# A change to a kernel

A Trainium2 kernel in raw Bass. Each change is traced through the code before it is run; then its result is given, and at the end why.

## The inputs

The reference program's inputs, by name, type and shape:

~~~text
L0_attn_hidden_states: float32 [2, 2048, 256]
L0_attn_Wq: float32 [256, 256]
L0_attn_bq: float32 [256]
L0_attn_Wqa: float32 [256, 16]
L0_attn_bqa: float32 [16]
L0_attn_Wk: float32 [256, 256]
L0_attn_bk: float32 [256]
L0_attn_Wka: float32 [256, 16]
L0_attn_bka: float32 [16]
L0_attn_Wt: float32 [256, 256]
L0_attn_bt: float32 [256]
L0_ffn_norm_weight: float32 [256]
L0_ffn_router_w: float32 [8, 256]
L0_ffn_sw1: float32 [256, 1024]
L0_ffn_sb1: float32 [1024]
L0_ffn_sw2: float32 [1024, 256]
L0_ffn_sb2: float32 [256]
L0_ffn_ew1: float32 [8, 256, 1024]
L0_ffn_eb1: float32 [8, 1024]
L0_ffn_ew2: float32 [8, 1024, 256]
L0_ffn_eb2: float32 [8, 256]
~~~

## The kernel

This version passes the check below. Parts that the changes do not touch are left out, as marked.

~~~python
from contextlib import ExitStack
import numpy as np
import concourse.bass as bass
from concourse import mybir
ALU = mybir.AluOpType
ACT = mybir.ActivationFunctionType
F32 = mybir.dt.float32
F32R = mybir.dt.float32r
BF16 = mybir.dt.bfloat16
I32 = mybir.dt.int32
U32 = mybir.dt.uint32
X = mybir.AxisListType.X
P = 128
D, KD = 256, 2
H, MH = 1024, 8
E = 8
NH = 16
B, S = 2, 2048
T = B * S
NT = T // P
# ... lines 21 to 23 left out
ZGRP = [(0, 8), (8, 16), (16, 24), (24, 32)]
ROWS = {"S": 4, "A": 4, "B": 2, "C": 1}
# ... lines 26 to 30 left out
SH = NT // 4
SA = 5
SZ = SH - SA
# ... lines 34 to 36 left out
PAIRS = 8
# ... lines 38 to 51 left out
C_ROW = C_TILE + NP
C_HILO = C_ROW + 1
C_ALL = C_HILO + 1
A_WQT = 0
# ... lines 56 to 65 left out
def build(nc, x, consts, attn, norm, bt, wpack, b1pack, b2pack, out):
    with ExitStack() as ctx:
        def sb(name, shape, dt=F32):
            return ctx.enter_context(nc.sbuf_tensor(name, shape, dt))
        def ps(name, shape):
            return ctx.enter_context(nc.psum_tensor(name, shape, F32))
        def sem(name):
            return ctx.enter_context(nc.semaphore(name))
        zs = nc.dram_tensor("token_in", [T, D], F32).ap()
        ys = nc.dram_tensor("token_out", [2 * T, D], F32).ap()
# ... lines 76 to 81 stand in the diff
        zscale = sb("zscale", [P, NT])
        dred = sb("dred", [P, B, KD])
        pq = sb("pq", [P, B, KD])
        pk = sb("pk", [P, B, KD])
        small = sb("small", [P, B, 8])
        mrow = sb("mrow", [1, B, 32])
        top = sb("top", [P, 8, NT])
        posm = sb("posm", [P, E, NT])
        sel = posm[:].rearrange("p e t -> p (e t)")[:, 0:P]
        own = posm[:].rearrange("p e t -> p (e t)")[:, P:P + 32]
        dtmp = posm[:].rearrange("p e t -> p (e t)")[:, P + 32:P + 32 + B * KD * NH].rearrange("p (b k h) -> p b k h", b=B, k=KD)
# ... lines 93 to 105 left out
        src = sb("src", [P, CW], U32)
        raw = sb("raw", [P, 2, W2])
        with ExitStack() as routing:
            routing.enter_context(nc.sbuf_tensor("two_slots", [P, 2, 2, W2], F32))
            unit_hot = [routing.enter_context(nc.sbuf_tensor(f"unit_hot{i}", [P, PAIRS, CW], BF16)) for i in range(2)]
            value_hot = [routing.enter_context(nc.sbuf_tensor(f"value_hot{i}", [P, PAIRS, 2, CW], BF16)) for i in range(2)]
            ones_hot = routing.enter_context(nc.sbuf_tensor("ones_hot", [P, NT * E], BF16))
            tri_hot = routing.enter_context(nc.sbuf_tensor("tri_hot", [P, 2, P], BF16))
# ... lines 114 to 127 stand in the diff
        pr, pr2, ra, oh1, oh2, oh = (route[:, i, :].rearrange("p (t e) -> p t e", e=E) for i in range(6))
        tot, inc = (route[:, i, :].rearrange("p (e t) -> p e t", e=E) for i in (6, 7))
        thr = route[:, 2, :].rearrange("p (e m) -> p e m", e=E)
        bcmp = flat[:, 0:(SLOTS + NBT + 2 * NCT) * E].rearrange("p (n e) -> p n e", e=E)
        late = flat[:, 4 * NT * E:]
        place = late[:, 0:2 * NP].rearrange("p (s n) -> p s n", s=2)
        part = late[:, 2 * NP:4 * NP].bitcast(U32).rearrange("p (s n) -> p s n", s=2)
        found = late[:, 4 * NP:4 * NP + 3 * CW].rearrange("p (s c) -> p s c", s=3)
        yo = flat[:, 0:4 * D].rearrange("p (r d) -> p r d", r=4)
        with ExitStack() as early:
            z_sb = early.enter_context(nc.sbuf_tensor("z_sb", [P, NT, D], F32))
            att = early.enter_context(nc.sbuf_tensor("att", [P, A_ALL], F32))
            cpair = early.enter_context(nc.sbuf_tensor("cpair", [2, B, D], F32R))
            one2 = early.enter_context(nc.sbuf_tensor("one2", [2, P], F32R))
            stats = early.enter_context(nc.sbuf_tensor("stats", [P, NT, 6], F32))
            ssum, sdif, sm2, mean, var, vare, rstd, nmr = (
                early.enter_context(nc.sbuf_tensor(name, [P, NT], F32))
                for name in ("ssum", "sdif", "sm2", "mean", "var", "vare", "rstd", "nmr"))
            gk = early.enter_context(nc.sbuf_tensor("gk", [P, KD, B, 32], F32))
            pool_sb = early.enter_context(nc.sbuf_tensor("pool_sb", [P, B, KD, NH], F32))
# ... lines 148 to 152 left out
        ring = [xT[:, r].rearrange("p k n -> p (k n)").rearrange("p (k t d) -> p k t d", k=2, t=2) for r in range(RING)]
        psT = ps("psT", [P, 2, 512])
        psU = ps("psU", [P, 4, 512])
# ... lines 156 to 163 left out
        wqT = att[:, A_WQT:A_WQT + KD * D].rearrange("p (k n) -> p k n", k=KD)
# ... lines 165 to 177 left out
        bk_ = spare[:, 1, 896:1024].rearrange("p (b k h) -> p b k h", b=B, k=KD)
# ... lines 179 to 190 left out
        first_loaded = [sem(f"first_loaded{t}") for t in range(2 * CH)]
        x_loaded = [sem(f"x_loaded{c}") for c in range(NC)]
        cst_loaded, table_loaded, att_loaded, fold_loaded = sem("cst_loaded"), sem("table_loaded"), sem("att_loaded"), sem("fold_loaded")
        nw_loaded, bt_loaded, rw_ready = sem("nw_loaded"), sem("bt_loaded"), sem("rw_ready")
        raw_loaded = [sem("raw_loaded0"), sem("raw_loaded1")]
        b1_loaded, b2_loaded = [sem("b1_loaded0"), sem("b1_loaded1")], [sem("b2_loaded0"), sem("b2_loaded1")]
        w_hi = [sem("w1_hi"), sem("w2_hi")]
        w_lo = [sem("w1_lo"), sem("w2_lo")]
        xhi_ready, xlo_ready = sem("xhi_ready"), sem("xlo_ready")
        hhi_ready, hlo_ready, rank_read = sem("hhi_ready"), sem("hlo_ready"), sem("rank_read")
        xin_loaded = [sem("xin_loaded0"), sem("xin_loaded1")]
        z_stored = [sem(f"z_stored{i}") for i in range(4)]
        unit_hot_ready, lane_hot_ready, value_hot_ready = sem("unit_hot_ready"), sem("lane_hot_ready"), sem("value_hot_ready")
        found_ps = sem("found_ps")
        y_stored = [sem(f"y_stored{r}") for r in range(4)]
        idx_ready = sem("idx_ready")
        bias_loaded = sem("bias_loaded")
        half_added, bias_added = sem("half_added"), sem("bias_added")
        dve_step, pool_step = sem("dve_step"), sem("pool_step")
        var_ready, rstd_ready, fill_ready = sem("var_ready"), sem("rstd_ready"), sem("fill_ready")
        nmr_ready, xn_even, xn_odd = sem("nmr_ready"), sem("xn_even"), sem("xn_odd")
        xnT_ps, xnT_ready = sem("xnT_ps"), sem("xnT_ready")
        fold_ps, aq_ready = sem("fold_ps"), sem("aq_ready")
        def by_batch(name):
            return [sem(f"{name}{b}") for b in range(B)]
        score_ps, rowmax_ready, rowmaxT_ps = by_batch("score_ps"), by_batch("rowmax_ready"), by_batch("rowmaxT_ps")
        headmax_ready, max_ps, bias_ready = by_batch("headmax_ready"), by_batch("max_ps"), by_batch("bias_ready")
        prob_ready, probT_ps, probT_ready = by_batch("prob_ready"), by_batch("probT_ps"), by_batch("probT_ready")
        pooled_ps, rsum_ready, pooled_div = by_batch("pooled_ps"), by_batch("rsum_ready"), by_batch("pooled_div")
        pooledT_ps, pooled_sb, headed_ps = by_batch("pooledT_ps"), by_batch("pooled_sb"), by_batch("headed_ps")
# ... lines 221 to 226 stand in the diff
        logits_sb, lgT_ps = sem("logits_sb"), sem("lgT_ps")
        logits_ps, el_ready, onehot_ready = sem("logits_ps"), sem("el_ready"), sem("onehot_ready")
        rank_ps, routed = sem("rank_ps"), sem("routed")
        up_ps, hid_ready, down_done, out_done = sem("up_ps"), sem("hid_ready"), sem("down_done"), sem("out_done")
        blkT_ps = sem("blkT_ps")
        combined_half = sem("combined_half")
        token_rows = [sem(f"token_rows{r}") for r in range(RING)]
        combined, out_stored = sem("combined"), sem("out_stored")
# ... lines 235 to 242 left out
        use = [min(max(g - SA + 1, 0), SLOTS + 1) for g in range(NG)]
        nth = [kinds[:g].count(kinds[g]) for g in range(NG)]
        late_w1 = [g > 0 and kinds[g - 1] + kinds[g] == "CA" for g in range(NG)]
        slot_of = [nth[g] + {"A": 0, "B": NA, "C": NA + NBT}[kinds[g]] for g in range(SA, SA + SLOTS)]
        unit_of = [{"A": 4 * nth[g], "B": 4 * NA + 2 * nth[g], "C": 4 * NA + 2 * NBT + nth[g]}[kinds[g]]
# ... lines 248 to 253 left out
        block = ctx.enter_context(nc.Block())
        @block.sync
        def _(sp):
            def load_x(c):
                sp.dma_start(x_sb[:, c * CH:(c + 1) * CH, :],
                             x_rows[:, c * CH:(c + 1) * CH, :]).then_inc(x_loaded[c], 16)
            for t in range(2 * CH):
                sp.dma_start(x_sb[:, t:t + 1, :], x_rows[:, t:t + 1, :]).then_inc(first_loaded[t], 16)
# ... lines 262 to 287 left out
            for c in range(NC):
                sp.wait_ge(z_even, 2 * (c + 1))
                sp.wait_ge(z_odd, 2 * (c + 1))
                sp.dma_start(zs_rows[:, c * CH:(c + 1) * CH, :],
                             z_sb[:, c * CH:(c + 1) * CH, :]).then_inc(z_stored[c // 2], 16)
            def store_rows(n):
# ... lines 294 to 297 left out
                sp.dma_start(out_rows[:, t:t + 2, :], x_sb[:, t:t + 2, :]).then_inc(out_stored, 16)
# ... lines 299 to 333 left out
        def _(pool):
# ... lines 335 to 339 left out
            for i, (a, z) in enumerate(ZGRP):
                pool.wait_ge(var2_ready, i + 1)
                nc.gpsimd.tensor_tensor(zscale[:, a:z], vare[:, a:z], half[:, 0:z - a], ALU.pow).then_inc(zscale_ready, 1)
# ... lines 343 to 370 left out
        def _(pe):
            mm = nc.tensor.matmul
            def busy(bank, n):
                for _ in range(n):
                    mm(bank, ident, cst[:, 0:256], start=True, stop=True)
            def turn_rows(q):
# ... lines 377 to 381 left out
                if q >= 2:
                    pe.wait_ge(xnT_ready, q - 1)
                for tt in range(2):
                    for k in range(KD):
                        last = nc.tensor.transpose(psT[:, q % 2, k * 256 + tt * P:k * 256 + (tt + 1) * P],
                                                   z_sb[:, 2 * q + tt, k * P:(k + 1) * P], ident)
                last.then_inc(xnT_ps, 1)
            def fold_query():
                pe.wait_ge(fold_loaded, 16)
                for k in range(KD):
                    for n in range(KD):
                        mm(psD[:, 0, C_FOLD + k * P:C_FOLD + (k + 1) * P], wqT[:, n, k * P:(k + 1) * P], wide(wqa[:, n, :], 32),
                           start=(n == 0), stop=(n == KD - 1))
                for g in range(4):
                    for n in range(KD):
                        last = mm(psD[32 * g:32 * g + 32, 0, C_SB:C_SB + P], wqa[:, n, :],
                                  att[:, A_BQ + n:A_BQ + n + 1].to_broadcast([P, P]), start=(n == 0), stop=(n == KD - 1))
                last.then_inc(fold_ps, 1)
            def fold_key(b):
                pe.wait_ge(gk_ready[b], 1)
                for k in range(KD):
                    for n in range(KD):
                        mm(psD[:, b, C_FOLD + k * P:C_FOLD + (k + 1) * P], wkT[:, n, k * P:(k + 1) * P], wide(gk[:, n, b, :], 32),
                           start=(n == 0), stop=(n == KD - 1))
                for g in range(4):
                    for n in range(KD):
                        last = mm(psD[32 * g:32 * g + 32, b, C_SB:C_SB + P], gk[:, n, b, :],
                                  att[:, A_BK + n:A_BK + n + 1].to_broadcast([P, P]), start=(n == 0), stop=(n == KD - 1))
                last.then_inc(key_ps[b], 1)
            def score(b, r):
                if r == 0:
                    pe.wait_ge(aq_ready, 1)
                    pe.wait_ge(xnT_ready, (b + 1) * NT // 4)
                else:
                    pe.wait_ge(key_ready[b], 1)
                for k in range(KD):
                    for g in range(4):
                        n = 4 * b + g
                        last = mm(psU[32 * g:32 * g + 32, b, :], aq[:, k, :] if r == 0 else bk_[:, b, k, :],
                                  xT[:, n, k, :], start=(k == 0), stop=(k == KD - 1))
                last.then_inc(score_ps[b], 1)
# ... lines 423 to 425 left out
            def spread_max(b, r):
                pe.wait_ge(headmax_ready[b], r + 1)
                for g in range(4):
                    last = mm(psD[32 * g:32 * g + 32, b, C_MAX:C_MAX + P], mrow[0:1, b, :], ones[0:1, 0:P],
                              start=True, stop=True)
                last.then_inc(max_ps[b], 1)
            def turn_probs(b, r):
                pe.wait_ge(prob_ready[b], r + 1)
                for j in range(4):
                    last = nc.tensor.transpose(psU[:, 2 + b, j * P:(j + 1) * P], prob[:, b, j * P:(j + 1) * P], ident)
                last.then_inc(probT_ps[b], 1)
            def pool_rows(b, r):
                pe.wait_ge(probT_ready[b], r + 1)
                for j in range(4):
                    for g in range(4):
                        mm(psD[32 * g:32 * g + 32, b, C_POOL:C_POOL + D], eT[:, b, j, g, :],
                           z_sb[:, b * (S // P) + 4 * g + j, :], start=(j == 0), stop=(j == 3))
                mm(psD[:, b, C_SUM:C_SUM + P], sel, small[:, b, 5:6].to_broadcast([P, P]), start=True, stop=True).then_inc(pooled_ps[b], 1)
# ... lines 444 to 449 left out
            def project_pooled(b, r):
                pe.wait_ge(pooled_sb[b], r + 1)
                pe.wait_ge(att_loaded, 16)
                wmat = (wq, wk)[r]
                for n in range(KD):
                    for k in range(KD):
                        last = mm(psD[:, b, C_HEAD + n * P:C_HEAD + (n + 1) * P], wmat[:, k, n * P:(n + 1) * P],
                                  wide(pool_sb[:, b, k, :], NH), start=(k == 0), stop=(k == KD - 1))
                last.then_inc(headed_ps[b], 1)
            def mix(b):
# ... lines 460 to 471 stand in the diff
                    pe.wait_ge(x1_ready, before[-1] + 1)
                b = 2 * q // (NT // B)
# ... lines 474 to 484 stand in the diff
                last.then_inc(proj_ps, 1)
            def turn_z(q):
                pe.wait_ge(z_even, q + 1)
                pe.wait_ge(z_odd, q + 1)
                if q >= 2:
                    pe.wait_ge(zT_ready, q - 1)
                for tt in range(2):
                    for k in range(KD):
                        last = nc.tensor.transpose(psT[:, q % 2, k * 256 + tt * P:k * 256 + (tt + 1) * P],
                                                   z_sb[:, 2 * q + tt, k * P:(k + 1) * P], ident)
                last.then_inc(zT_ps, 1)
            def router(b):
                pe.wait_ge(zT_ready, (b + 1) * NT // 4)
                pe.wait_ge(rw_ready, 1)
                for k in range(KD):
                    for g in range(4):
                        n = 4 * b + g
                        last = mm(psD[32 * g:32 * g + 32, b, :], rwT[:, k, :], xT[:, n, k, :],
                                  start=(k == 0), stop=(k == KD - 1))
                last.then_inc(logits_ps, 1)
            def ranks():
                pe.wait_ge(onehot_ready, 1)
                mm(psT[:, 1, 0:NT * E], tri_hot[:, 0, :], ones_hot[:], start=True, stop=True)
                mm(psT[:, 1, NT * E:2 * NT * E], tri_hot[:, 1, :], ones_hot[:], start=True, stop=True).then_inc(rank_ps, 1)
# ... lines 509 to 516 left out
            def find(i):
                pe.wait_ge(lane_hot_ready, i + 1)
                pe.wait_ge(value_hot_ready, i + 1)
                for n in range(PAIRS):
                    last = mm(psT[:, 0, 0:2 * CW], lane_hot[:, i % 2, n, :],
# ... lines 522 to 524 left out
            def up_rows(g):
# ... lines 526 to 528 left out
                for j in range(2):
                    n = G0[g] + j
                    pe.wait_ge(hid_ready, n - 3)
                    acc = psU[:, n % 4, :]
                    cols = [slice(k * H + j * 512, k * H + (j + 1) * 512) for k in range(KD)]
                    for k in range(KD):
                        mm(acc, xhl[:, k, 0, 0:P], whi[slot][:, cols[k]], start=(k == 0), stop=False)
                        mm(acc, xhl[:, k, 0, 0:P], wlo[slot][:, cols[k]], start=False, stop=False)
                    for k in range(KD):
                        last = mm(acc, xhl[:, k, 1, 0:P], whi[slot][:, cols[k]], start=False, stop=(k == KD - 1))
                    last.then_inc(up_ps, 1)
            def turn_hidden(g):
                for j in range(2):
                    n = G0[g] + 2 + j
                    pe.wait_ge(hid_ready, n - 1)
                    for i in range(4):
                        last = nc.tensor.transpose(psU[:, n % 4, i * P:(i + 1) * P], hid[:, (n - 2) % 4, i * P:(i + 1) * P], ident)
                    last.then_inc(up_ps, 1)
            def up(g, slot, groups=None):
                pe.wait_ge(xhi_ready, g + 1)
                rows, per = nrow[g] * P, 4 // nrow[g]
                for j in groups or range(2 * nrow[g]):
# ... lines 551 to 553 left out
                    for i in range(per):
                        acc = psU[:, n % 4, i * rows:(i + 1) * rows]
                        cols = [slice(k * H + (j * per + i) * P, k * H + (j * per + i + 1) * P) for k in range(KD)]
                        for k in range(KD):
                            mm(acc, whi[slot][:, cols[k]], xhl[:, k, 0, 0:rows], start=(k == 0), stop=False)
                        for k in range(KD):
                            mm(acc, wlo[slot][:, cols[k]], xhl[:, k, 0, 0:rows], start=False, stop=False)
                        if j == 0 and i == 0:
                            pe.wait_ge(xlo_ready, g + 1)
                        for k in range(KD):
                            last = mm(acc, whi[slot][:, cols[k]], xhl[:, k, 1, 0:rows], start=False, stop=(k == KD - 1))
                    last.then_inc(up_ps, 1)
            def down(g, slot):
                rows = nrow[g] * P
                for q in range(nrow[g]):
# ... lines 569 to 575 left out
                    def high(c):
# ... lines 577 to 583 left out
                        part = slice(c * rows + q * P, c * rows + (q + 1) * P)
                        mm(acc, hhi[:, part], wpair[slot][:, :, c * D:(c + 1) * D], start=(c == 0), stop=False)
                    def rest(c):
                        if q == 0 and c * rows % 512 == 0:
                            pe.wait_ge(hlo_ready, L0[g] + c * rows // 512 + 1)
                        part = slice(c * rows + q * P, c * rows + (q + 1) * P)
                        return mm(acc[:, 1, :], hlo[:, part], whi[slot][:, c * D:(c + 1) * D], start=False, stop=(c == MH - 1))
# ... lines 591 to 610 left out
            for _ in range(18):
                mm(psU[:, 3, 0:256], flat[:, 0:P], flat[:, 0:256], start=True, stop=True)
# ... lines 613 to 619 left out
            busy(psU[:, 3, 0:256], 1)
# ... lines 621 to 627 left out
            pool_rows(0, 0)
            busy(psU[:, 3, 0:256], 1)
# ... lines 630 to 638 left out
            busy(psU[:, 3, 0:256], 1)
# ... lines 640 to 643 left out
            pool_rows(0, 1)
            spread_max(1, 0)
            pe.wait_ge(xnT_ready, NT // 2)
# ... lines 647 to 650 left out
            pool_rows(1, 0)
            mix(0)
            turn_pooled(1, 0)
            project(0)
            project_pooled(1, 0)
            project(1)
            fold_key(1)
            project(2)
            score(1, 1)
            project(3)
            turn_max(1, 1)
            project(4)
            spread_max(1, 1)
# ... lines 664 to 679 stand in the diff
            turn_z(5)
            project(11)
            turn_z(6)
            project(12)
            turn_z(7)
            project(13)
            project(14)
            project(15)
            router(0)
            turn_z(8)
            turn_z(9)
# ... lines 691 to 693 left out
            turn_z(10)
            pe.wait_ge(x1_ready, NT // 2 - 2)
            up(0, 0, (1,))
            turn_z(11)
            pe.wait_ge(x1_ready, NT // 2)
            up(0, 0, (2,))
            turn_z(12)
            turn_z(13)
            up(0, 0, (3,))
            turn_z(14)
            turn_z(15)
# ... lines 705 to 725 left out
        def _(act):
            copy = ACT.Copy
            def rows_out(q):
                act.wait_ge(xnT_ps, q + 1)
                nc.scalar.activation(xT[:, q // 2, :, q % 2 * 256:(q % 2 + 1) * 256],
                                     psT[:, q % 2, :].rearrange("p (k n) -> p k n", k=KD),
                                     copy).then_inc(xnT_ready, 1)
            def normalise_odd(i):
                act.wait_ge(nmr_ready, i + 1)
# ... lines 735 to 745 stand in the diff
                    nc.scalar.activation(whi[slot][:, half], raw[:, h, half], copy).then_inc(w_hi[h], 1)
            def exponentials(b, r):
                act.wait_ge(bias_ready[b], r + 1)
                nc.scalar.activation(prob[:, b, :], psU[:, b, :], ACT.Exp, bias=small[:, b, 4:5], scale=SCALE,
                                     accum_out=small[:, b, 5:6]).then_inc(prob_ready[b], 1)
            def probs_out(b, r):
                act.wait_ge(probT_ps[b], r + 1)
                nc.scalar.activation(eT[:, b].rearrange("p i g h -> p (i g h)"), psU[:, 2 + b, :],
                                     copy).then_inc(probT_ready[b], 1)
            def pooled_out(b, r):
                act.wait_ge(rsum_ready[b], r + 1)
                nc.scalar.activation(pooled[:, b, :], psD[:, b, C_POOL:C_POOL + D], copy,
# ... lines 758 to 764 stand in the diff
                    last = nc.scalar.activation(xT[:, q // 2, k, q % 2 * 256:(q % 2 + 1) * 256], psT[:, q % 2, k * 256:(k + 1) * 256],
                                                copy, scale=nw[:, k:k + 1])
                last.then_inc(zT_ready, 1)
            def logits_out(r):
                act.wait_ge(logits_ps, r + 1)
                nc.scalar.activation(lgT[:, r, :], psD[:, r, :], copy).then_inc(logits_sb, 1)
            def turned_hi(g):
                rows = nrow[g] * P
                if kinds[g] == "S":
# ... lines 774 to 777 left out
                    for k in range(KD):
                        last = nc.scalar.activation(xhl[:, k, 0, :], xT[:, nth[g], k, :], copy)
                else:
                    act.wait_ge(blkT_ps, g - SA + 1)
                    for k in range(KD):
                        last = nc.scalar.activation(xhl[:, k, 0, 0:rows], psT[:, k, 0:rows], copy, scale=nw[:, k:k + 1])
                last.then_inc(xhi_ready, 1)
            def rows_outs(first, end):
                for q in range(first, end):
                    rows_out(q)
            def z_outs(first, end):
                for q in range(first, end):
                    z_out(q)
            normalise_odd(0)
            rows_outs(0, 4)
            normalise_odd(1)
            rows_outs(4, 8)
            normalise_odd(2)
            rows_out(8)
            exponentials(0, 0)
            rows_out(9)
            probs_out(0, 0)
# ... lines 800 to 828 stand in the diff
                u, rows, per = use[g], nrow[g] * P, 4 // nrow[g]
                n = G0[g] + j
                act.wait_ge(up_ps, n + 1)
                if n >= 4:
                    act.wait_ge(hlo_ready, lows_before[n - 4] + 1)
                if kinds[g] == "C" and j < 2:
                    nc.scalar.activation(hid[:, n % 4, :], psU[:, n % 4, :], copy).then_inc(hid_ready, 1)
                    return
                for i in range(per):
                    m = (j - 2 if kinds[g] == "C" else j) * per + i
                    acc = psU[:, n % 4, i * rows:(i + 1) * rows]
# ... lines 840 to 853 left out
            z_out(10)
            evict(0, 1)
            z_out(11)
            logits_out(0)
            evict(0, 2)
            z_outs(12, 14)
            evict(0, 3)
            z_outs(14, 16)
            logits_out(1)
            def row_values(i):
                act.wait_ge(unit_hot_ready, i + 1)
                nc.scalar.activation(value_hot[i % 2][:, :, 0, :], unit_hot[i % 2][:], copy,
                                     scale=cst[:, C_ROW:C_ROW + 1]).then_inc(value_hot_ready, 1)
            for r in range(2):
                act.wait_ge(lgT_ps, r + 1)
                nc.scalar.activation(
                    pr[:, r * 16:(r + 1) * 16, :].rearrange("p (g i) e -> p i g e", g=4),
                    psT[:, r, :].rearrange("p (i g e) -> p i g e", i=4, g=4)[:, :, :, 0:E],
                    ACT.Exp, scale=-1.0).then_inc(el_ready, 1)
# ... lines 873 to 878 stand in the diff
                if g == FIND:
                    row_values(2)
                if g + 1 < NG:
                    turned_hi(g + 1)
                if g == FIND:
                    row_values(3)
                    row_values(4)
                    row_values(5)
# ... lines 887 to 893 left out
                if g == 0:
                    act.wait_ge(rank_ps, 1)
                    nc.scalar.activation(posm[:], psT[:, 1, 0:NT * E].rearrange("p (t e) -> p e t", e=E), copy)
                    nc.scalar.activation(tot[:], psT[:, 1, NT * E:2 * NT * E].rearrange("p (t e) -> p e t", e=E),
                                         copy).then_inc(rank_read, 1)
                if g + 1 < NG and use[g + 1] > use[g]:
                    u = use[g + 1]
                    if g == SA - 1:
                        split_hi(0, u, 2 * u % 4)
# ... lines 903 to 905 left out
                    split_hi(1, u, (2 * u + 1) % 4)
                    if u + 1 <= SLOTS + 1 and not late_w1[g + 1]:
                        act.wait_ge(up_ps, G0[g + 1])
                        split_hi(0, u + 1, 2 * (u + 1) % 4)
        @block.vector
        def _(dve):
            count = [0]
            def link(ins):
                count[0] += 1
                ins.then_inc(dve_step, 1)
                dve.wait_ge(dve_step, count[0])
            V = nc.vector
            def moments(a, z, rms, ready):
                st = stats[:, a:z, :]
                V.tensor_tensor(ssum[:, a:z], st[:, :, 1], st[:, :, 4], ALU.add)
                V.tensor_tensor(sm2[:, a:z], st[:, :, 2], st[:, :, 5], ALU.add)
                link(V.tensor_tensor(sdif[:, a:z], st[:, :, 1], st[:, :, 4], ALU.subtract))
# ... lines 923 to 932 left out
            def stats_of(c):
                if c >= 2:
                    dve.wait_ge(x_loaded[c], 16)
                for t in range(c * CH, (c + 1) * CH):
                    if c < 2:
                        dve.wait_ge(first_loaded[t], 16)
                    last = V.bn_stats(stats[:, t, :], x_sb[:, t, :])
# ... lines 940 to 949 left out
            def normalise_even(a, z):
                for t in [t for t in by_dve if a <= t < z]:
                    V.tensor_scalar(z_sb[:, t, :], x_sb[:, t, :], mean[:, t:t + 1], rstd[:, t:t + 1],
                                    ALU.subtract, ALU.mult).then_inc(xn_even, 1)
            def folded_query():
                dve.wait_ge(fold_ps, 1)
                V.tensor_copy(aq[:], psD[:, 0, C_FOLD:C_FOLD + KD * P].rearrange("p (k h) -> p k h", k=KD)[:, :, 0:32])
                for b in range(B):
# ... lines 958 to 966 left out
            def row_max(b, r):
                dve.wait_ge(score_ps[b], r + 1)
                V.tensor_reduce(small[:, b, 1:2], psU[:, b, :], X, ALU.max).then_inc(rowmax_ready[b], 1)
# ... lines 970 to 973 left out
            def softmax_bias(b, r):
# ... lines 975 to 980 left out
                link(V.tensor_tensor(small[:, b, 3:4], small[:, b, 0:1], small[:, b, 2:3], ALU.subtract))
                V.tensor_scalar(small[:, b, 4:5], small[:, b, 3:4], SCALE, None, ALU.mult).then_inc(bias_ready[b], 1)
            def first_lo(h, n):
                half = slice(n * W2 // 2, (n + 1) * W2 // 2)
                dve.wait_ge(w_hi[h], n + 1)
                last = V.tensor_tensor(wlo[h][:, half], raw[:, h, half], whi[h][:, half].bitcast(F32), ALU.subtract)
                if n:
                    last.then_inc(w_lo[h], 1)
# ... lines 989 to 991 left out
            def add_groups(b, r):
                dve.wait_ge(pooledT_ps[b], r + 1)
                V.tensor_reduce(pool_sb[:, b], psD[:, b, C_POOL:C_POOL + D]
                                .rearrange("p (k g h) -> p k h g", k=KD, g=4)[:, :, 0:NH, :], X,
                                ALU.add).then_inc(pooled_sb[b], 1)
# ... lines 997 to 1012 left out
            def pooled_key(b):
                dve.wait_ge(att_loaded, 16)
                own_head(b, 1)
                link(V.tensor_tensor(dred[:, b, :], dred[:, b, :], att[:, A_BK:A_BK + KD], ALU.add))
                link(V.tensor_tensor(pk[:, b, :], dred[:, b, :], pq[:, b, :], ALU.mult))
                for n in range(KD):
                    last = V.scalar_tensor_tensor(gt[:, b, n, :], wt[:, n, :], pk[:, b, n:n + 1], eye[:, n, :],
# ... lines 1020 to 1049 stand in the diff
                dve.wait_ge(xhi_ready, g + 1)
                rows = nrow[g] * P
                for k in range(KD):
                    if kinds[g] == "S":
                        last = V.tensor_tensor(xhl[:, k, 1, :], xT[:, nth[g], k, :], xhl[:, k, 0, :].bitcast(F32), ALU.subtract)
                    else:
                        last = V.scalar_tensor_tensor(xhl[:, k, 1, 0:rows], psT[:, k, 0:rows], nw[:, k:k + 1],
                                                      xhl[:, k, 0, 0:rows].bitcast(F32), ALU.mult, ALU.subtract)
# ... lines 1058 to 1079 left out
            reciprocal_sum(0, 0)
            offsets(3)
            normalise_even(24, 28)
            add_groups(0, 0)
            normalise_even(28, 32)
            dve.wait_ge(table_loaded, 16)
            pooled_query(0)
            folded_key(0)
# ... lines 1088 to 1138 stand in the diff
                dve.wait_ge(hid_ready, n + 1)
                if nrow[g] < 4 or (g == 0 and j < 4):
                    V.tensor_copy(hhi[:, part], hid[:, n % 4, :]).then_inc(hhi_ready, 1)
                    dve.wait_ge(hhi_ready, (casts[g] if g else 0) + j + 1)
                    if kinds[g] == "C":
                        dve.wait_ge(down_done, Q0[g])
                V.tensor_tensor(hlo[:, part], hid[:, n % 4, :], hhi[:, part].bitcast(F32),
                                ALU.subtract).then_inc(hlo_ready, 1)
# ... lines 1147 to 1158 left out
            def whole_half(u, n):
                half = slice(n * W2 // 2, (n + 1) * W2 // 2)
# ... lines 1161 to 1164 left out
            def out_rows_of(g, q):
                n, u = Q0[g] + q, use[g]
                acc = psD[:, n % 2, :].rearrange("p (s n) -> p s n", s=2)
                if kinds[g] == "S":
                    row = x_sb[:, 4 * nth[g] + q, :]
# ... lines 1170 to 1183 left out
            def half_lo(h, u, n):
                half = slice(n * W2 // 2, (n + 1) * W2 // 2)
                slot = (2 * u + h) % 4
                dve.wait_ge(w_hi[h], 2 * u + n + 1)
                last = V.tensor_tensor(wlo[slot][:, half], raw[:, h, half], whi[slot][:, half].bitcast(F32), ALU.subtract)
# ... lines 1189 to 1226 left out
            def shared_bias(i):
# ... lines 1228 to 1230 left out
                for t in range(3 * i, min(NT, 3 * i + 3)):
                    V.tensor_tensor(x_sb[:, t, :], x_sb[:, t, :], b2s[:], ALU.add).then_inc(bias_added, 1)
# ... lines 1233 to 1239 left out
                link(V.scalar_tensor_tensor(line(ra), line(ra), -float(E), iota.rearrange("p t e -> p (t e)"),
                                            ALU.mult, ALU.add))
                link(V.tensor_reduce(top[:, row + 1, :], ra[:], X, ALU.min))
                link(V.tensor_scalar(top[:, row + 1, :], top[:, row + 1, :], float(E), None, ALU.add))
                link(V.tensor_tensor(onehot[:], iota, over_e(top[:, row + 1, :]), ALU.is_equal))
            lows(0, 0, 4)
            dve.wait_ge(el_ready, 2)
            link(V.tensor_scalar(line(pr), line(pr), 1.0, None, ALU.add))
# ... lines 1248 to 1253 stand in the diff
            V.tensor_copy(tri_hot[:].rearrange("p s n -> p (s n)"), cst[:, C_TRI:C_TRI + 2 * P])
            V.tensor_tensor(ones_hot[:], line(oh1), line(oh2), ALU.add).then_inc(onehot_ready, 1)
            out_rows_of(0, 1)
            link(V.tensor_tensor(top[:, 4, :], top[:, 0, :], top[:, 2, :], ALU.add))
            link(V.tensor_scalar(top[:, 4, :], top[:, 4, :], EPS_W, None, ALU.add))
            link(V.reciprocal(top[:, 5, :], top[:, 4, :]))
            V.tensor_tensor(top[:, 6, :], top[:, 0, :], top[:, 5, :], ALU.mult)
            link(V.tensor_tensor(top[:, 7, :], top[:, 2, :], top[:, 5, :], ALU.mult))
# ... lines 1262 to 1264 left out
            def counts():
# ... lines 1266 to 1268 left out
                link(V.tensor_tensor(tot[:], inc[:], tot[:], ALU.subtract))
# ... lines 1270 to 1279 left out
            def places():
# ... lines 1281 to 1295 left out
                V.tensor_tensor(lift[:, 0, :], offs[:, 1, :], edge[:, 0, :], ALU.subtract)
                link(V.tensor_tensor(lift[:, 1, :], offs[:, 2, :], edge[:, 1, :], ALU.subtract))
                link(V.tensor_tensor(lift[:, 1, :], lift[:, 1, :], lift[:, 0, :], ALU.subtract))
                link(V.tensor_tensor(lift[:, 0, :], lift[:, 0, :], offs[:, 0, :], ALU.subtract))
# ... lines 1300 to 1340 left out
            def hot(i):
                pair = slice(i * PAIRS, (i + 1) * PAIRS)
                unit, lane = (place[:, s, pair].rearrange("p (n o) -> p n o", o=1) for s in range(2))
# ... lines 1344 to 1350 left out
                V.tensor_tensor(value_hot[i % 2][:, :, 1, :], unit_hot[i % 2][:],
                                tiles[:, pair].to_broadcast([P, PAIRS, CW]), ALU.mult).then_inc(lane_hot_ready, 1)
# ... lines 1353 to 1398 left out
            def combine(n, summed):
# ... lines 1400 to 1402 left out
                for k in range(2):
                    for i in range(2):
# ... lines 1405 to 1407 left out
                        V.scalar_tensor_tensor(x_sb[:, t, :], ring[r][:, k, i, :], top[:, 6 + k, t:t + 1], x_sb[:, t, :],
# ... lines 1409 to 1443 left out
def kernel(**inputs):
# ... lines 1445 to 1475 left out
    out = nc.dram_tensor("out", (B, S, D), F32, kind="ExternalOutput").ap()
    build(nc, *args, out)
    return run_bass_kernel_spmd(nc, [feeds], core_ids=[0]).results[0]["out"]
~~~

## The check

Each version is built for the chip and then run in the instruction-level simulator with its race detector on. The run must end, and the outputs must be finite and agree with the reference within bounds. A version can fail by a data race, a semaphore race, a deadlock, NaN or inf, wrong values, a read of memory that it has not written, or a refusal by the build. The simulator fills memory that was never written with NaN and refuses most reads of bytes that still belong to an earlier tile.

## Change 1, to the kernel above

~~~diff
--- before.py
+++ after.py
@@ -76,6 +76,8 @@
         x_sb = sb("x_sb", [P, NT, D])
         with ExitStack() as experts:
             w3 = experts.enter_context(nc.sbuf_tensor("w3", [P, 2, W2], F32R))
+        with ExitStack() as projection:
+            xlow = projection.enter_context(nc.sbuf_tensor("xlow", [P, SH, KD, 512], F32R))
         xT = sb("xT", [P, SH, KD, 512])
         cst = sb("cst", [P, C_ALL])
         nw = sb("nw", [P, KD])
@@ -114,14 +116,18 @@
         w = sb("w", [P, 3, 2, W2], F32R)
         wpair = [w[:, 0], w[:, 1], w[:, 2], w3]
         whi, wlo = ([pair[:, i, :] for pair in wpair] for i in range(2))
+        xhigh = [w[:, 1 + b].rearrange("p s (i k n) -> p (s i) k n", k=KD, n=512) for b in range(B)]
         b1 = sb("b1", [P, 2, MH])
         b2 = sb("b2", [P, 2, D])
         b2s = sb("b2s", [P, D])
         with ExitStack() as routing:
             lane_hot = routing.enter_context(nc.sbuf_tensor("lane_hot", [P, 2, PAIRS, P], BF16))
         xin = sb("xin", [P, 2, 4, D])
+        with ExitStack() as projection:
+            projection.enter_context(nc.sbuf_tensor("mixes", [P, B, KD, D], F32))
+            mhl = projection.enter_context(nc.sbuf_tensor("mhl", [P, 2, KD, D], F32R))
         fold = sb("fold", [P, 2, B, KD, D])
-        gt, mt = fold[:, 0], fold[:, 1]
+        gt = fold[:, 0]
         flat = fold[:].rearrange("p a b k d -> p (a b k d)")
         prob = flat[:, 0:B * 512].rearrange("p (b n) -> p b n", b=B)
         route = flat.rearrange("p (r n) -> p r n", r=8)
@@ -221,6 +227,8 @@
         gk_ready, key_ps, key_ready = by_batch("gk_ready"), by_batch("key_ps"), by_batch("key_ready")
         mix_ready, m_ps, m_ready, crow_ready = by_batch("mix_ready"), by_batch("m_ps"), by_batch("m_ready"), by_batch("crow_ready")
         proj_ps, x1_ready = sem("proj_ps"), sem("x1_ready")
+        xhigh_ready, xlow_ready = sem("xhigh_ready"), sem("xlow_ready")
+        m_low, crow_ps = by_batch("m_low"), by_batch("crow_ps")
         var2_ready, zscale_ready = sem("var2_ready"), sem("zscale_ready")
         z_even, z_odd, zT_ps, zT_ready = sem("z_even"), sem("z_odd"), sem("zT_ps"), sem("zT_ready")
         nmr2_ready = sem("nmr2_ready")
@@ -460,12 +468,13 @@
                 pe.wait_ge(mix_ready[b], 1)
                 for k in range(KD):
                     for n in range(KD):
-                        mm(psU[:, b, k * D:(k + 1) * D], wqT[:, n, k * P:(k + 1) * P], gt[:, b, n, :],
-                           start=(n == 0), stop=(n == KD - 1))
+                        last = mm(psU[:, b, k * D:(k + 1) * D], wqT[:, n, k * P:(k + 1) * P], gt[:, b, n, :],
+                                  start=(n == 0), stop=(n == KD - 1))
+                last.then_inc(m_ps[b], 1)
                 for n in range(KD):
                     last = mm(psD[0:32, b, 0:D], bqrep[:, n, :], gt[:, b, n, :], start=(n == 0), stop=(n == KD - 1))
-                last.then_inc(m_ps[b], 1)
-            proj_bank = [2 * (q % 2) if q < NT // 4 else q % 4 for q in range(NT // 2)]
+                last.then_inc(crow_ps[b], 1)
+            proj_bank = [2 * ((q + 1) % 2) if q < NT // 4 else q % 4 for q in range(NT // 2)]
             def project(q):
                 before = [p for p in range(q) if proj_bank[p] == proj_bank[q]]
                 if before:
@@ -474,11 +483,21 @@
                 if q % (NT // 4) == 0:
                     pe.wait_ge(m_ready[b], 1)
                 pair = psU[:, proj_bank[q], :].rearrange("p (t n) -> p t n", t=2)
+                n = q // 2
+                cols = [slice((2 * q + tt) % 4 * P, ((2 * q + tt) % 4 + 1) * P) for tt in range(2)]
+                pe.wait_ge(xhigh_ready, n + 1)
                 for tt in range(2):
-                    t = 2 * q + tt
                     for k in range(KD):
-                        mm(pair[:, tt, :], xT[:, t // 4, k, t % 4 * P:(t % 4 + 1) * P], mt[:, b, k, :],
-                           start=(tt == 0 and k == 0), stop=False)
+                        mm(pair[:, tt, :], xhigh[b][:, n % 4, k, cols[tt]], mhl[:, 0, k, :], start=(tt == 0 and k == 0), stop=False)
+                pe.wait_ge(xlow_ready, n + 1)
+                for tt in range(2):
+                    for k in range(KD):
+                        mm(pair[:, tt, :], xlow[:, n, k, cols[tt]], mhl[:, 0, k, :], start=False, stop=False)
+                if q % (NT // 4) == 0:
+                    pe.wait_ge(m_low[b], 1)
+                for tt in range(2):
+                    for k in range(KD):
+                        mm(pair[:, tt, :], xhigh[b][:, n % 4, k, cols[tt]], mhl[:, 1, k, :], start=False, stop=False)
                 if q % (NT // 4) == 0:
                     pe.wait_ge(crow_ready[b], 1)
                 last = mm(pair, one2[:, :], cpair[:, b:b + 1, :].to_broadcast([2, 2, D]), start=False, stop=True)
@@ -664,16 +683,16 @@
             project(5)
             turn_probs(1, 1)
             project(6)
+            pool_rows(1, 1)
             turn_z(0)
-            pool_rows(1, 1)
             turn_z(1)
-            turn_z(2)
             turn_pooled(1, 1)
             project_pooled(1, 1)
             project(7)
             mix(1)
+            turn_z(2)
+            project(8)
             turn_z(3)
-            project(8)
             project(9)
             turn_z(4)
             project(10)
@@ -735,11 +754,11 @@
                 for t in [t for t in by_act if GRP[i][0] <= t < GRP[i][1]]:
                     nc.scalar.activation(z_sb[:, t, :], x_sb[:, t, :], ACT.Identity, bias=nmr[:, t:t + 1],
                                          scale=rstd[:, t:t + 1]).then_inc(xn_odd, 1)
-            def z_rows_odd(i):
-                act.wait_ge(nmr2_ready, i + 1)
-                for t in range(ZGRP[i][0] + 1, ZGRP[i][1], 2):
+            def z_rows(a, z):
+                act.wait_ge(nmr2_ready, a // 8 + 1)
+                for t in range(a, z):
                     nc.scalar.activation(z_sb[:, t, :], x_sb[:, t, :], ACT.Identity, bias=nmr[:, t:t + 1],
-                                         scale=zscale[:, t:t + 1]).then_inc(z_odd, 1)
+                                         scale=zscale[:, t:t + 1]).then_inc(z_odd if t % 2 else z_even, 1)
             def split_hi(h, u, slot):
                 act.wait_ge(raw_loaded[h], 16 * (u + 1))
                 for half in (slice(0, W2 // 2), slice(W2 // 2, W2)):
@@ -758,7 +777,11 @@
                                      scale=small[:, b, 6:7]).then_inc(pooled_div[b], 1)
             def mix_out(b):
                 act.wait_ge(m_ps[b], 1)
-                nc.scalar.activation(mt[:, b].rearrange("p k n -> p (k n)"), psU[:, b, :], copy).then_inc(m_ready[b], 1)
+                nc.scalar.activation(mhl[:, 0].rearrange("p k n -> p (k n)"), psU[:, b, :], copy).then_inc(m_ready[b], 1)
+            def rows_high(n):
+                act.wait_ge(xnT_ready, 2 * (n + 1))
+                nc.scalar.activation(xhigh[n // 4][:, n % 4].rearrange("p k n -> p (k n)"),
+                                     xT[:, n].rearrange("p k n -> p (k n)"), copy).then_inc(xhigh_ready, 1)
             def z_out(q):
                 act.wait_ge(zT_ps, q + 1)
                 for k in range(KD):
@@ -800,29 +823,36 @@
             rows_outs(10, 12)
             pooled_out(0, 0)
             normalise_odd(3)
-            rows_outs(12, 16)
+            rows_outs(12, 14)
+            rows_high(0)
+            rows_high(1)
+            rows_outs(14, 16)
             exponentials(0, 1)
             probs_out(0, 1)
-            split_hi(0, 0, 0)
+            rows_high(2)
+            rows_high(3)
             pooled_out(0, 1)
             exponentials(1, 0)
             probs_out(1, 0)
             pooled_out(1, 0)
             mix_out(0)
-            split_hi(1, 0, 1)
+            for n in range(4, 8):
+                rows_high(n)
+            split_hi(0, 0, 0)
             exponentials(1, 1)
-            z_rows_odd(0)
             probs_out(1, 1)
+            z_rows(0, 8)
             act.wait_ge(nw_loaded, 16)
             z_out(0)
+            pooled_out(1, 1)
             z_out(1)
-            pooled_out(1, 1)
-            z_out(2)
             mix_out(1)
-            z_out(3)
-            z_rows_odd(1)
-            z_outs(4, 8)
-            z_rows_odd(2)
+            z_outs(2, 4)
+            z_rows(8, 16)
+            z_outs(4, 6)
+            z_rows(16, 20)
+            z_outs(6, 8)
+            z_rows(20, 24)
             turned_hi(0)
             z_outs(8, 10)
             def evict(g, j):
@@ -873,6 +903,8 @@
             act.wait_ge(z_stored[3], 32)
             for j in range(4, 8):
                 evict(0, j)
+                if j == 5:
+                    split_hi(1, 0, 1)
             for g in range(NG):
                 if g:
                     hidden(g)
@@ -1020,30 +1052,41 @@
                                                   ALU.mult, ALU.add)
                 last.then_inc(mix_ready[b], 1)
             def bias_row(b):
-                dve.wait_ge(m_ps[b], 1)
+                dve.wait_ge(crow_ps[b], 1)
                 link(V.tensor_tensor(crow, psD[0:2, b, 0:D], bt_bc[0:2, :], ALU.add))
                 link(V.tensor_copy(chi.bitcast(F32R), crow))
                 V.scalar_tensor_tensor(cpair[:, b, :], chi, cst[0:2, C_HILO:C_HILO + 1], crow,
                                        ALU.mult, ALU.add).then_inc(crow_ready[b], 1)
+            def mix_low(b):
+                dve.wait_ge(m_ready[b], 1)
+                V.tensor_tensor(mhl[:, 1].rearrange("p k n -> p (k n)"), psU[:, b, :],
+                                mhl[:, 0].rearrange("p k n -> p (k n)").bitcast(F32), ALU.subtract).then_inc(m_low[b], 1)
+            def rows_low(n):
+                dve.wait_ge(score_ps[n // 4], 2)
+                dve.wait_ge(xhigh_ready, n + 1)
+                V.tensor_tensor(xlow[:, n].rearrange("p k n -> p (k n)"), xT[:, n].rearrange("p k n -> p (k n)"),
+                                xhigh[n // 4][:, n % 4].rearrange("p k n -> p (k n)").bitcast(F32),
+                                ALU.subtract).then_inc(xlow_ready, 1)
             def add_rows(q):
                 dve.wait_ge(proj_ps, q + 1)
                 pair = x_sb[:, 2 * q:2 * q + 2, :]
-                V.tensor_tensor(pair, psU[:, 2 * (q % 2) if q < NT // 4 else q % 4, :]
+                V.tensor_tensor(pair, psU[:, 2 * ((q + 1) % 2) if q < NT // 4 else q % 4, :]
                                 .rearrange("p (t n) -> p t n", t=2), pair, ALU.add).then_inc(x1_ready, 1)
                 dve.wait_ge(x1_ready, q + 1)
-                for t in (2 * q, 2 * q + 1):
-                    last = V.bn_stats(stats[:, t, :], x_sb[:, t, :])
-                return last
-            def second_moments(i):
+                V.bn_stats(stats[:, 2 * q, :], x_sb[:, 2 * q, :])
+                link(V.bn_stats(stats[:, 2 * q + 1, :], x_sb[:, 2 * q + 1, :]))
+            def second_moments_of(i):
                 a, z = ZGRP[i]
-                link(add_rows(z // 2 - 1))
                 moments(a, z, True, var2_ready)
-            def z_rows_even(i):
+            def z_offsets(i):
                 dve.wait_ge(zscale_ready, i + 1)
                 a, z = ZGRP[i]
                 V.scalar_tensor_tensor(nmr[:, a:z], mean[:, a:z], -1.0, zscale[:, a:z],
                                        ALU.mult, ALU.mult).then_inc(nmr2_ready, 1)
-                for t in range(a, z, 1 if i == len(ZGRP) - 1 else 2):
+            def last_z_rows():
+                i = len(ZGRP) - 1
+                dve.wait_ge(zscale_ready, i + 1)
+                for t in range(*ZGRP[i]):
                     V.tensor_scalar(z_sb[:, t, :], x_sb[:, t, :], mean[:, t:t + 1], zscale[:, t:t + 1],
                                     ALU.subtract, ALU.mult).then_inc(z_odd if t % 2 else z_even, 1)
             def turned_lo(g):
@@ -1088,51 +1131,63 @@
             row_max(0, 1)
             head_max(0, 1)
             softmax_bias(0, 1)
+            rows_low(0)
             row_max(1, 0)
             head_max(1, 0)
+            rows_low(1)
             reciprocal_sum(0, 1)
             softmax_bias(1, 0)
             add_groups(0, 1)
+            rows_low(2)
             pooled_key(0)
             reciprocal_sum(1, 0)
+            rows_low(3)
+            mix_low(0)
             dve.wait_ge(bt_loaded, 16)
             bias_row(0)
             add_groups(1, 0)
-            first_lo(0, 0)
+            add_rows(0)
             pooled_query(1)
-            add_rows(0)
+            add_rows(1)
             folded_key(1)
-            add_rows(1)
             add_rows(2)
             row_max(1, 1)
+            add_rows(3)
             head_max(1, 1)
-            second_moments(0)
+            second_moments_of(0)
             add_rows(4)
             softmax_bias(1, 1)
-            z_rows_even(0)
+            rows_low(4)
+            z_offsets(0)
             add_rows(5)
+            rows_low(5)
             add_rows(6)
+            rows_low(6)
             reciprocal_sum(1, 1)
             V.tensor_copy(rwT.rearrange("p k n -> p (k n)"), rw_in).then_inc(rw_ready, 1)
+            add_groups(1, 1)
+            rows_low(7)
+            pooled_key(1)
+            add_rows(7)
+            second_moments_of(1)
+            mix_low(1)
+            bias_row(1)
+            z_offsets(1)
+            add_rows(8)
+            first_lo(0, 0)
+            add_rows(9)
+            add_rows(10)
+            add_rows(11)
+            second_moments_of(2)
+            add_rows(12)
             first_lo(0, 1)
-            add_groups(1, 1)
-            pooled_key(1)
-            second_moments(1)
-            bias_row(1)
-            z_rows_even(1)
-            first_lo(1, 0)
-            add_rows(8)
-            add_rows(9)
-            first_lo(1, 1)
-            add_rows(10)
-            second_moments(2)
-            add_rows(12)
-            z_rows_even(2)
+            z_offsets(2)
             add_rows(13)
             add_rows(14)
-            second_moments(3)
+            add_rows(15)
+            second_moments_of(3)
             turned_lo(0)
-            z_rows_even(3)
+            last_z_rows()
             def low(g, j):
                 n = G0[g] + (j + 2 if kinds[g] == "C" else j)
                 part = slice(j * 512, (j + 1) * 512)
@@ -1248,6 +1303,8 @@
             link(V.reciprocal(line(pr), line(pr)))
             best(pr, 0, oh1)
             lows(0, 4, 8)
+            first_lo(1, 0)
+            first_lo(1, 1)
             out_rows_of(0, 0)
             link(V.scalar_tensor_tensor(line(pr2), line(oh1), -2.0, line(pr), ALU.mult, ALU.add))
             best(pr2, 2, oh2)
~~~

### Trace

1. Hunks in order.
   - `xlow` [P,8,2,512] F32R joins a closed stack just before `xT`.
   - `xhigh[b]` views `w[:, 1+b]`. `mixes` and `mhl` sit in a closed stack before `fold`, and `mt` goes.
   - New semaphores: `xhigh_ready`, `xlow_ready`, `m_low`, `crow_ps`.
   - `mix` splits its signal. `proj_bank` flips to 2,0,2,0 for q<8. `project` becomes three F32R product passes plus the bias.
   - PE order of `pool_rows(1,1)`, `turn_z(0..3)` and `project(8)` changes.
   - ACT: `z_rows`, `mix_out` to `mhl[:,0]`, `rows_high`, new order, `split_hi(1,0,1)` after `evict(0,5)`.
   - DVE: `mix_low`, `rows_low`, split moments and z steps, new order, `first_lo(1,*)` after `lows(0,4,8)`.

2. Allocation. `w3`, then `xlow`, are released before `xT` is allocated, so all three start at one address. `xlow` is 8·2·512·4 = 32 KiB, as is `xT`, so `xlow[:,n]` lies exactly on `xT[:,n]`. `mixes` is 2·2·256 = 1024 words and `mhl` 1024 words. They cover `fold[:,0]` (`gt`) and `fold[:,1]` (old `mt`). No space grows. `w[:,1+b]` is 2·2048 = 4096 words = 4·1024, so `(s i)` gives 4 blocks. The shape holds.

3. Does `rows_low(n)` destroy `xT` under a reader? It writes in place, element on element. Readers are `score(b,0)`, `score(b,1)` and `rows_high(n)`. The lines `dve.wait_ge(score_ps[n // 4], 2)` and `dve.wait_ge(xhigh_ready, n + 1)` cover all three. For n=4, `score_ps[1]` reaches 2 after `score(1,1)`, already awaited by `row_max(1,1)`.

4. Does `z_out(q)` overwrite `xlow` too soon? It writes block q//2, half q%2, the columns that `project(q)` reads. z rows 2q, 2q+1 need moments, which need `add_rows(q)` and hence `proj_ps`. Then `turn_z(q)` and `zT_ps` follow. Ordered for q=0, 8 and 15.

5. `mhl` is shared by both batches. `mix_out(1)` waits `m_ps[1]`, raised by `mix(1)`, which follows `project(7)` on PE. The Trainium skill's TensorE page says matmuls complete in program order, so `project(7)` has read `mhl`. `mix_low(1)` follows through `m_ready[1]`. `project(8)` waits `m_ready[1]`, then `m_low[1]` before its third pass.

6. PSUM banks. M for b=0 is in `psU[:,0]`, and `mix_low(0)` reads it late. `project(0)` writes bank 2 and waits `m_low[0]`; `project(1)` then takes bank 0. Bank 2 held `probT` of batch 0, released by `probT_ready[0]` ≥ 2 in `pool_rows(0,1)`. M for b=1 is in bank 1. `project(8)` uses bank 0 (waits x1 ≥ 8), and `project(9)` uses bank 1 after `m_low[1]`. `project(10)` waits x1 ≥ 7. `project(11)` uses bank 3, whose `probT` read was awaited in `pool_rows(1,1)`. The DVE index `2 * ((q + 1) % 2)` matches. Later `up` groups 1 and 2 wait x1 ≥ 14 and 16; the bank 1 and 2 adds are 13 and 14. Group 0's lines are left out.

7. Accumulation. `start` occurs only at tt=0, k=0 of the first pass. It clears the bank's bits; tt=1 columns then overwrite, and later passes add. The group ends with `one2`·`cpair`. The sum is hi·hi + lo·hi + hi·lo plus bias, accurate enough. Operands `xhigh`, `xlow`, `mhl` are all F32R and written as F32R by ACT or DVE. `mix_low` has one PSUM input, which is legal.

8. `bias_row` now waits `crow_ps[b]`, raised by the last `bqrep` matmul. That closes the signal moved off `m_ps`.

9. `z_even` and `z_odd` now have two writers. Could rows 24..31 from DVE satisfy a wait meant for ACT's rows 20..23? `last_z_rows` follows `turned_lo(0)`, which waits `xhi_ready` ≥ 1. `turned_hi(0)` sits after `z_rows(20, 24)` in ACT's strict FIFO. So the increments stay ordered. `z_rows` waits: a=0→1, 8→2, 16→3, 20→3, matching `z_offsets(0..2)`.

10. `z_rows(16,20)` overwrites `z_sb` rows that `pool_rows(1,1)` reads. ACT passed `mix_out(1)` (`m_ps[1]`), behind `pool_rows(1,1)` on PE. Closed.

11. Deadlock, first stretch. DVE `rows_low(2)` needs `rows_high(2)`, after `probs_out(0,1)`, whose bias came from `softmax_bias(0,1)`. `mix_low(0)` needs `mix_out(0)`, behind `pooled_out(1,0)`; `reciprocal_sum(1,0)` is already issued. `add_groups(1,0)` needs `turn_pooled(1,0)`, ahead of `project(0)`. `project(0)` then finds `xlow_ready` 4, `m_low[0]` and `crow_ready[0]`. `add_rows(3)` precedes `head_max(1,1)`, while PE puts `project(3)` before `turn_max(1,1)`; `project(3)` needs only x1 ≥ 2. No cycle.

12. Middle. `add_rows(4)` precedes `softmax_bias(1,1)`; PE runs `project(4)` before `spread_max(1,1)`, with x1 ≥ 3. `exponentials(1,1)` follows `rows_high(4..7)` and `split_hi(0,0,0)`, which need only loads and own results. `turn_z(0)` needs `z_rows(0,8)`, needing `z_offsets(0)`, issued before `add_rows(5)`. `pooled_key(1)` needs `project_pooled(1,1)`, behind `turn_z(1)`, `pooled_out(1,1)` and `add_groups(1,1)`; all are available. `project(7)` needs x1 ≥ 6, then `mix(1)`, `mix_out(1)`, `mix_low(1)`.

13. End. `turn_z(4)` needs `z_rows(8,16)`, after `z_outs(2,4)`, fed by `turn_z(3)` behind `project(8)`. `z_rows(16,20)` needs `z_offsets(2)`, behind `add_rows(12)`. `project(12)` follows `turn_z(6)`, which needs `zT_ready` 5 from `z_outs(4,6)`, earlier on ACT. `add_rows` runs for 0..15 once each, in order, so `x1_ready` counts match.

14. Slot 1. `split_hi(1,0,1)` overwrites `xhigh[0]` long after `project(7)`, ordered by many `zT_ps` waits. `lows(0,4,8)` needs `evict(0,7)`, after the split. `first_lo(1,*)` comes before `out_rows_of(0,0)`, which needs `down`. Whether SP waits on `w_lo[1]` for a raw reload before the z stores is left out; ACT waits `z_stored[3]` before that split, so such a wait would hang. The printed lines show none.

15. Slot 2. `xhigh[1]` overlays the region of the routing bf16 buffers. `tri_hot` and `ones_hot` are written after DVE has passed `proj_ps` 16, so the projection reads are done. Aliases such as `spare` are defined in left-out lines.

16. Weighing. No printed line gives a fault. The riskiest new access is the in-place `rows_low` write over `xT`, closed by `dve.wait_ge(score_ps[n // 4], 2)` and `dve.wait_ge(xhigh_ready, n + 1)`. Next is the reuse of `mhl`, closed by PE order before `m_ps[1]`. The remaining doubt is hidden aliases of `w` and the hidden SP waits. The forecast is that the version will pass.

Verdict before the run: it passes the check (chance of passing: 80 in 100).

### Result

The version passed the check. It also gave the right result on a Trainium2 chip.

## Why change 1 passed

A near version failed with a data race:

~~~text
PsumBankConflict: PSUM bank conflict (core 0): PE WRITE(psU) and the earlier DVE READ(psU) both use PSUM bank 2, partitions 0-31, and nothing orders them: the earlier instruction is DVE instruction #129 and engine PE is only synchronized with DVE instructions through #127.
Prior Instruction I-8353 : DVE TensorTensor wait:S[m_ready0]>=1 out=[dt.float32r@mhl_set+512:[[1024, 128], [1, 512]]] in=[dt.float32@psU_set:[[2048, 128], [1, 512]], dt.float32@mhl_set:[[1024, 128], [1, 512]]] op=AluOpType.subtract  update:S[m_low0]++1
[cut]
~~~

From that version to this one:

~~~diff
--- before.py
+++ after.py
@@ -475,5 +475,5 @@
                     last = mm(psD[0:32, b, 0:D], bqrep[:, n, :], gt[:, b, n, :], start=(n == 0), stop=(n == KD - 1))
                 last.then_inc(crow_ps[b], 1)
-            proj_bank = [2 * (q % 2) if q < NT // 4 else q % 4 for q in range(NT // 2)]
+            proj_bank = [2 * ((q + 1) % 2) if q < NT // 4 else q % 4 for q in range(NT // 2)]
             def project(q):
                 before = [p for p in range(q) if proj_bank[p] == proj_bank[q]]
@@ -1071,5 +1071,5 @@
                 dve.wait_ge(proj_ps, q + 1)
                 pair = x_sb[:, 2 * q:2 * q + 2, :]
-                V.tensor_tensor(pair, psU[:, 2 * (q % 2) if q < NT // 4 else q % 4, :]
+                V.tensor_tensor(pair, psU[:, 2 * ((q + 1) % 2) if q < NT // 4 else q % 4, :]
                                 .rearrange("p (t n) -> p t n", t=2), pair, ALU.add).then_inc(x1_ready, 1)
                 dve.wait_ge(x1_ready, q + 1)
~~~

The easiest place to break is M's PSUM bank, `psU[:, b, :]`, which now has two readers. `mix_out` raises `m_ready[b]` after the ACT copy, but DVE's `mix_low` reads the same bank after that. `project(0)` starts on `pe.wait_ge(m_ready[b], 1)` and runs its high and low passes before `pe.wait_ge(m_low[b], 1)`. Its first matmul must therefore avoid bank 0.

`proj_bank = [2 * ((q + 1) % 2) if q < NT // 4 else q % 4 ...]` puts `project(0)` in `psU[:, 2]`. `project(1)` takes bank 0 only after PE has passed the `m_low[0]` wait. For batch 1, M sits in bank 1, `project(8)` writes bank 0, and `project(9)` takes bank 1 after `m_low[1]`.

The near version had `2 * (q % 2)`, so `project(0)` wrote bank 0. The message names the DVE subtract, #129, which waits on `m_ready0` and updates `m_low0`; PE was synchronized only through #127. The PE write is likely `project(0)`'s first pass. The message's bank 2 is likely `psU[:, 0]`, because `psT` fills two banks first.

The rule comes from the message and the Trainium skill's PSUM page: two engines on one bank and quadrant need ordering. In the earlier kernel only ACT's copy to `mt` read M there, and `m_ready` covered it.

The trace in hindsight. The forecast was right. Step 6 decided it: "`project(0)` writes bank 2 and waits `m_low[0]`; `project(1)` then takes bank 0". That is exactly the difference from the near version. Recounted, the `x1_ready` needs of 8 for `project(8)`, 7 for `project(10)` and 6 for `project(7)` hold. Step 16 ranked the in-place `rows_low` write and the `mhl` reuse above this bank reuse, so its ranking missed the place the near run exposed, though step 6 had closed it. The passing run settles for this version the doubts left open in steps 6, 14 and 15 about left-out lines: group 0's bank wait, a possible SP wait on `w_lo[1]`, and the hidden aliases.

To carry over. When a PSUM result gains a second reader on another engine, check that the next matmul into that bank is ordered after that reader too, here by a wait on its own semaphore, and not only after the first reader.
